# Sigmoid attention, gated FFN, ALiBi softmax attention and FFN, two batches

A Trainium2 kernel in raw Bass, and a series of changes to it. Each change is traced through the code, then its result is given.

`plan()` lays out one list of events that all engines walk in the same order, each acting only on its own part. A unit is one fill of a PSUM pair by the tensor engine, in slot `k % NPAIR` of three; the fill raises `filled`, and the engine named by `who` takes the result and raises `act_took` or `dve_took`. `room` lets the tensor engine refill a slot only when the unit three places earlier has been taken, at the `order` that the plan counted for it. In the softmax attention, max units and their `mt` transposes run ahead of the `exp` units; `pv` accumulates into `aux[half]`, and `otS`, `ot`, `tt` and `wo` carry a finished query tile to the residual. The sync engine moves query stacks into `qs_words`, with `stack_moved` and `max_moved` counting the DMAs.

## The inputs

The reference program's inputs, by name, type and shape:

~~~text
L0_attn_a_x: float32 [2, 1024, 512]
L0_attn_a_bv_q: float32 [4, 128]
L0_attn_a_bv_k: float32 [4, 128]
L0_attn_a_bv_v: float32 [4, 128]
L0_attn_b_Wqkv: float32 [512, 544]
L0_attn_b_Wo: float32 [512, 512]
L0_ffn_weight: float32 [512, 512]
L0_ffn_bias: float32 [512]
L0_ffn_gate_w: float32 [8, 512]
L0_ffn_in_channel_scale: float32 [8, 512]
L0_ffn_out_channel_scale: float32 [8, 512]
~~~

## The kernel

This version passes the check below. Parts that the changes do not touch are left out, as marked.

~~~python
from contextlib import ExitStack
import numpy as np
import concourse.bass as bass
import concourse.mybir as mybir
F32 = mybir.dt.float32
F32R = mybir.dt.float32r
BF16 = mybir.dt.bfloat16
ALU = mybir.AluOpType
ACT = mybir.ActivationFunctionType
AX = mybir.AxisListType
B, T, D = 2, 1024, 512
P = 128
NT = T // P
KT = D // P
CH = 512
NC = T // CH
TPC = CH // P
HA = 4
HB, DH = 32, 16
HP = P // 2
G = HB // 2
GQ = 4
QR = 32
E = 8
EPS = 1e-5
NEG = -1e30
R_SLOPE, R_OFF, R_MAX = 3 * DH, 3 * DH + 2, 3 * DH + 4
R_VALUE = R_SLOPE
NFIX = HP - R_SLOPE
NQS = 3
RS = 64
NPAIR = 3
NPB = 6
WORK = 2 * HA * T + 4 * TPC * CH + KT * CH
NKST = sum(2 * P * (a + 1) for a in range(NT // 2))
LEAD = 4
RATE_PERIOD = 4
MAX_RATE = 3
MOVE_BEHIND = 4
FIRST = 0
TAIL_AT = 52
KEYS_AT = 3
GROUP_ORDER = ("exp", "max", "pv", "exp", "max")
LAG = 2
def plan():
    units, events, count = [], [], {"act": 0, "dve": 0}
    def unit(who, kind, *args):
        count[who] += 1
        units.append(dict(kind=kind, args=args, who=who, order=count[who], k=len(units), slot=len(units) % NPAIR))
        events.append(("unit", units[-1]))
    def step(kind, *args):
        events.append((kind,) + args)
    def norm(b, l, c, stats=TPC):
        for t in range(TPC * (c + 1) - stats, TPC * (c + 1)):
            step("stats", b, l, t)
        step("norm", b, l, c)
    def turn(b, l, c):
        for t in range(TPC * c, TPC * (c + 1), 2):
            unit("act", "turn", b, l, t)
    def outs(b, f, *tiles):
        for t in tiles:
            unit("dve", "out", b, f, t)
            if f == 1 and t % 2 == 1:
                step("store", b, t - 1)
    def head(b):
        norm(b, 0, 0)
        turn(b, 0, 0)
        step("qT", b, 0)
    def sigs(b, m):
        for i in range(0, TPC * (m // HA + 1), 2):
            unit("act", "sig", b, m, i)
    def attn_a(b, first, last, *between):
        between = list(between)
        for m in range(first, last):
            c = m // HA
            for i in range(0, TPC * (c + 1), 2):
                unit("act", "sig", b, m, i)
                if between:
                    between.pop(0)()
            if m >= 1:
                step("weigh", b, m - 1)
# ... lines 82 to 90 left out
    for b in range(B):
# ... lines 92 to 100 left out
        if b == 0:
            unit("dve", "wT", 0, 0)
            unit("dve", "wT", 0, 1)
            step("halves")
        attn_a(b, HA, HA + 1)
        norm(b, 1, 0)
        attn_a(b, HA + 1, HA + 2)
        turn(b, 1, 0)
        unit("dve", "logits", b, 0, 0)
        attn_a(b, HA + 2, HA + 3, lambda: step("soft", b, 0, 0), lambda: unit("act", "rT", b, 0, 0),
               lambda: unit("dve", "ins", b, 0, 0, 0), lambda: unit("dve", "ins", b, 0, 0, 1))
        attn_a(b, HA + 3, NC * HA, *[lambda t=t: outs(b, 0, t) for t in range(TPC)])
        norm(b, 2, 0)
        step("weigh", b, NC * HA - 1)
        norm(b, 1, 1)
        turn(b, 2, 0)
        unit("dve", "q", b, 0, 0)
        turn(b, 1, 1)
        unit("dve", "logits", b, 0, 1)
        unit("dve", "q", b, 0, 1)
        step("soft", b, 0, 1)
        unit("act", "rT", b, 0, 1)
        unit("dve", "ins", b, 0, 1, 0)
        unit("dve", "ins", b, 0, 1, 1)
        unit("dve", "q", b, 0, 2)
        unit("dve", "q", b, 0, 3)
        step("stack", b, 0)
        step("stack", b, 1)
        outs(b, 0, *range(TPC, NT))
        norm(b, 2, 1)
        unit("act", "k", b, 0)
        unit("act", "v", b, 0)
        first, rest = softmax_events()
        def softmax(e):
            if e[0] == "unit":
                unit("act" if e[1] == "exp" else "dve", e[1], b, *e[2:])
                if e[1] == "mt" and e[2] == 1:
                    step("stack", b, 2)
                if e[1] == "mt" and e[2] == MOVE_BEHIND:
                    step("stack", b, 3)
            else:
                step(e[0], b, *e[1:])
        def some(n):
            for e in first[:n]:
                softmax(e)
            del first[:n]
        turn(b, 2, 1)
        for k in range(KT):
            unit("dve", "q", b, 1, k)
            some(FIRST)
        unit("act", "k", b, 1)
        some(FIRST)
        unit("act", "v", b, 1)
        some(len(first))
        tail = [lambda: norm(b, 3, 0), lambda: turn(b, 3, 0), lambda: unit("dve", "logits", b, 1, 0),
                lambda: step("soft", b, 1, 0), lambda: step("stats", b, 3, TPC),
                lambda: unit("act", "rT", b, 1, 0),
                lambda: unit("dve", "ins", b, 1, 0, 0), lambda: unit("dve", "ins", b, 1, 0, 1),
                lambda: outs(b, 1, 0), lambda: outs(b, 1, 1),
                lambda: step("stats", b, 3, TPC + 1), lambda: outs(b, 1, 2), lambda: outs(b, 1, 3)]
        if b + 1 < B:
            tail += [lambda: None, lambda: norm(b + 1, 0, 0), lambda: None,
                     lambda: turn(b + 1, 0, 0), lambda: step("qT", b + 1, 0)]
        group = 0
        for e in rest:
            softmax(e)
            if e[0] == "pv":
                group += 1
                if group > TAIL_AT and tail:
                    tail.pop(0)()
            if e == ("unit", "ot", NT - 1, 1) and b + 1 < B:
                assert not tail
                step("va", b + 1, 0)
                attn_a(b + 1, 0, 1)
        assert not tail
        norm(b, 3, 1, TPC - 2)
        if b + 1 < B:
            attn_a(b + 1, 1, 2)
        turn(b, 3, 1)
        unit("dve", "logits", b, 1, 1)
        step("soft", b, 1, 1)
        if b + 1 < B:
            sigs(b + 1, 2)
        unit("act", "rT", b, 1, 1)
        unit("dve", "ins", b, 1, 1, 0)
        unit("dve", "ins", b, 1, 1, 1)
        if b + 1 < B:
            step("weigh", b + 1, 1)
            sigs(b + 1, 3)
        outs(b, 1, *range(TPC, NT))
    return units, events
def softmax_events():
    groups = [(qt, half, kt) for qt in range(NT) for half in range(2) for kt in range(qt + 1)]
    extra = [[] for _ in groups]
    at, room_left = len(groups), 0
    first = []
    for qt in reversed(range(NT)):
        start = qt * (qt + 1) - LEAD
        if at > start:
            at, room_left = start, MAX_RATE
        us = [("mt", qt)] + [("max", qt, c, g) for c in reversed(range(qt // TPC + 1)) for g in reversed(range(G))]
        for u in us:
            if room_left == 0:
                at, room_left = at - 1, MAX_RATE - (at % RATE_PERIOD == 0)
            (extra[at] if at >= 0 else first).insert(0, ("unit",) + u)
            if u[0] == "max":
                room_left -= 1
    ev = []
    waiting = []
    for n, (qt, half, kt) in enumerate(groups):
        ahead = extra[n]
        waiting.append((qt, half, kt))
        exps = [("unit", "exp", qt, half, kt, gp) for gp in range(2)]
        for what in GROUP_ORDER:
            if what == "exp":
                ev.append(exps.pop(0))
            elif what == "max" and ahead:
                ev.append(ahead.pop(0))
            elif what == "pv" and len(waiting) > LAG:
                q2, h2, k2 = waiting.pop(0)
                ev.append(("pv", q2, h2, k2))
                ev += after(q2, h2, k2)
        ev += ahead
    for q2, h2, k2 in waiting:
        ev.append(("pv", q2, h2, k2))
        ev += after(q2, h2, k2)
    return first, put_off(ev)
def after(qt, half, kt):
    if kt < qt:
        return []
    return [("late", 1, ("unit", "ot", qt, half))] + ([("late", 2, ("unit", "tt", qt)), ("late", 3, ("unit", "wo", qt))] if half == 1 else [])
def put_off(ev):
    out, late = [], []
    for e in ev:
# ... lines 235 to 237 left out
        out.append(e)
        if e[0] == "pv":
            for x in late:
                x[0] -= 1
# ... lines 242 to 244 left out
def build(nc, x_in, bv_q, bv_k, bv_v, wqkv_in, wo_in, w_in, bias_in, gate_in, ics_in, ocs_in, cq_in, ramp_in, out):
    units, events = plan()
    with ExitStack() as ctx:
        def sb(name, shape, dt=F32):
            return ctx.enter_context(nc.sbuf_tensor(name, shape, dt))
        def psum(name, shape, dt=F32):
            return ctx.enter_context(nc.psum_tensor(name, shape, dt))
        def sem(name):
            return ctx.enter_context(nc.semaphore(name))
# ... lines 254 to 257 left out
        with nc.sbuf_tensor("xn", [P, NT, D], F32) as xn:
            pass
        qT_hi = sb("qT_hi", [P, NC, KT, CH], F32R)
        with nc.sbuf_tensor("work", [P, WORK], F32) as work:
            pass
        with nc.sbuf_tensor("before_early", [P, WORK - KT * CH], F32):
            with nc.sbuf_tensor("q_early", [P, KT, CH], F32R) as q_early:
# ... lines 265 to 268 left out
        with nc.sbuf_tensor("signs", [P, 2, KT, D], F32) as signs:
# ... lines 270 to 312 left out
        NQS_WORDS = G * 2 * P
        assert NQS_WORDS == HA * T == 2 * TPC * CH
        def area(at, *shape):
            n = int(np.prod(shape))
            names = "abcd"[:len(shape)]
            v = work[:, at:at + n]
            if len(shape) > 1:
                v = v.rearrange(f"p ({' '.join(names)}) -> p {' '.join(names)}", **dict(zip(names[1:], shape[1:])))
            return v
# ... lines 322 to 400 left out
        def took_at(u):
            return took[u["who"]], u["order"]
        unit_of = {(u["kind"],) + u["args"]: u for u in units}
        def turned(b, l, t):
            return took_at(unit_of["turn", b, l, t - t % 2])
        def norm_T(l, c):
            return xnT_early if (l, c) == (1, 0) else xnT[:, :, c * CH:(c + 1) * CH]
        norm_order = {e[1:]: n for n, e in enumerate(e for e in events if e[0] == "norm")}
        stats_order = {e[1:]: n for n, e in enumerate(e for e in events if e[0] == "stats")}
        def normed(b, l, t):
            return norm_order[b, l, t // TPC] * TPC + t % TPC + 1
        def ffn_index(b, f, c):
            return (2 * b + f) * NC + c
        def tile_index(b, f, t):
            return (2 * b + f) * NT + t
        def last_max(b, qt):
            return unit_of["max", b, qt, qt // TPC, G - 1]
        def last_exp(b, qt):
            return unit_of["exp", b, qt, 1, qt, 1]
        exp_list = {b: [u for u in units if u["kind"] == "exp" and u["args"][0] == b] for b in range(B)}
        exp_index = {u["k"]: n for b in range(B) for n, u in enumerate(exp_list[b])}
        PV_PER = sum(2 * (q + 1) for q in range(NT))
        MASKS = TPC
        def pv_index(b, qt, half, kt):
            return b * PV_PER + qt * (qt + 1) + half * (qt + 1) + kt
        def diag_widths(c, i):
            return max(i * P - c * CH, 0)
        @block.sync
        def _(eng):
            xv = x_in.rearrange("b (t p) d -> b p t d", p=P)
            ov = out.rearrange("b (t p) d -> b p t d", p=P)
            def move_stack(b, a):
                if b == 0 and a == 0:
                    eng.wait_ge(cq_ready, 1)
                eng.wait_ge(*took_at(unit_of["q", b, a // 2, KT - 1]))
                if a >= NQS:
                    eng.wait_ge(filled, last_exp(b, 2 * (a - NQS) + 1)["k"] + 1)
                for j in range(2):
                    r = j * HP + R_SLOPE
                    for i in range(2):
                        at = (2 * i + j) * NFIX
                        eng.dma_start(qs_words[r:r + NFIX, a % NQS, :, i * P:(i + 1) * P],
                                      cq[at:at + NFIX, :, :].bitcast(F32)).then_inc(stack_moved[a], 16)
                lo = a % 2 * 2 * P
                for hh in range(8):
# ... lines 446 to 474 left out
        def _(eng):
# ... lines 476 to 498 left out
            def pad_weights():
                eng.wait_ge(big_loaded, 16 * 11)
                for j in range(2):
                    for part in range(3):
                        eng.tensor_copy(wk[:, :, j, part * DH:(part + 1) * DH], wqkv[:, :, HB * DH:HB * DH + DH]
                                        ).then_inc(pads_ready, 1)
                eng.tensor_copy(wk[:, :, 0, R_VALUE:HP], wqkv[:, :, HB * DH + DH:]).then_inc(pads_ready, 1)
            def after_norm(b, l, c):
                n = norm_order[b, l, c]
                mine = slice(TPC * c, TPC * (c + 1))
                eng.wait_ge(ln_var, n + 1)
                eng.tensor_tensor(rstd[:, mine], ve[:, mine], neghalf[:, mine], ALU.pow).then_inc(ln_rstd, 1)
                for t in range(TPC):
                    tile = TPC * c + t
                    if l in (1, 3):
                        eng.wait_ge(bias_copied, 1)
                        eng.wait_ge(xn_ready, normed(b, l, tile))
                        eng.tensor_tensor(x[:, tile, :], x[:, tile, :], bias_bc[:, :], ALU.add).then_inc(biased, 1)
            def stage_a_values(b, c):
                eng.wait_ge(setup_out, 2)
                if b > 0 and c == 0:
                    eng.wait_ge(pv_done, b * PV_PER)
                for t in range(TPC * c, TPC * (c + 1)):
                    eng.wait_ge(xn_ready, normed(b, 0, t))
                    eng.tensor_tensor(va[:, t, :], xn[:, t, :], vbc[:, :], ALU.mult).then_inc(va_ready, 1)
            def mask(u):
                b, m, i0 = u["args"]
                c = m // HA
                for i in (i0, i0 + 1):
                    if i >= TPC * c:
                        w = diag_widths(c, i)
                        blk = aw[m % 2][:, i, w:w + P]
                        eng.wait_ge(*took_at(u))
                        eng.affine_select(out=blk, in_=blk, compare_op=ALU.is_ge, fill=0.0, base=0,
                                          pattern=[[1, P]], channel_multiplier=-1).then_inc(aw_masked, 1)
            def stack_keys(b, c):
                eng.wait_ge(keys_step, 5 * (b * NC + c + 1))
                eng.wait_ge(biased, NT * (2 * b + 1))
                for a in (2 * c, 2 * c + 1):
                    n_k = 2 * P * (a + 1)
                    for j in range(2):
                        r = j * HP
                        eng.tensor_tensor(kst[a][r:r + HP, j, :], keys[r:r + HP, 0:n_k], ramp[r:r + HP, T - n_k:T],
                                          ALU.add).then_inc(kst_ready, 1)
                eng.wait_ge(kst_ready, b * NT + (c + 1) * NT // 2)
            for e in events:
# ... lines 545 to 550 left out
                elif e[0] == "halves":
                    eng.wait_ge(*took_at(unit_of["wT", 0, 1]))
                    eng.wait_ge(aw_masked, MASKS * HA)
                    eng.memset(kst_all[HP:P, 0, :].bitcast(F32), 0.0).then_inc(halves_zeroed, 1)
# ... lines 555 to 557 left out
                elif e[0] == "unit" and e[1]["kind"] == "sig":
                    mask(e[1])
                elif e[0] == "unit" and e[1]["kind"] == "k":
                    stack_keys(*e[1]["args"])
        @block.scalar
        def _(eng):
# ... lines 564 to 575 left out
                for half in range(2):
                    w = wqkv[:, kt, 0:HB * DH].rearrange("p (m h n) -> p m h n", m=KT, h=2)
                    eng.dma_start(w[:, :, half, :],
                                  wqkv_in[kt * P:(kt + 1) * P, half * D // 2:(half + 1) * D // 2]
                                  .rearrange("p (m n) -> p m n", m=KT)).then_inc(big_loaded, 16)
            eng.dma_start(wqkv[:, :, HB * DH:], wqkv_in.rearrange("(k p) n -> p k n", p=P)[:, :, HB * DH:]
                          ).then_inc(big_loaded, 16)
            eng.dma_start(wo[:, :, :], wo_in.rearrange("(k p) n -> p k n", p=P)).then_inc(big_loaded, 16)
            eng.dma_start(ramp[:, :], ramp_in).then_inc(big_loaded, 16)
            for e in events:
                if e[0] == "sign":
                    eng.wait_ge(w_in_sem, 16)
                    eng.activation(wsg, wraw, ACT.Sign).then_inc(sign_ready, 1)
                if e[0] == "soft":
                    _, b, f, c = e
                    mine = slice(TPC * c, TPC * (c + 1))
                    eng.wait_ge(*took_at(unit_of["logits", b, f, c]))
                    eng.activation(lexp[:, mine, :], lsub[:, mine, :], ACT.Exp).then_inc(exp_ready, 1)
                if e[0] != "unit":
                    continue
                u = e[1]
                kind, args, bank = u["kind"], u["args"], pair[u["slot"]]
                if kind in ("turn", "sig", "rT", "out", "q", "k", "v", "exp"):
                    eng.wait_ge(filled, u["k"] + 1)
                if kind == "turn":
                    _, l, t = args
                    at = t % TPC * P
                    eng.activation(norm_T(l, t // TPC)[:, :, at:at + 2 * P], bank[:, :, :].rearrange("p a (b q) -> p (a b) q", b=2),
                                   ACT.Copy).then_inc(act_took, 1)
                elif kind == "sig":
                    b, m, i = args
                    c = m // HA
                    if m >= 2 and i == 0:
                        eng.wait_ge(av_done, b * HA * NC + m - 1)
                    if i + 1 < TPC * c:
                        eng.activation(aw[m % 2][:, i:i + 2, :], bank[:, :, :], ACT.Sigmoid).then_inc(act_took, 1)
                    else:
                        w0, w1 = diag_widths(c, i), diag_widths(c, i + 1)
                        eng.activation(aw[m % 2][:, i, w0:CH], bank[:, 0, w0:CH], ACT.Sigmoid)
                        eng.activation(aw[m % 2][:, i + 1, w1:CH], bank[:, 1, w1:CH], ACT.Sigmoid).then_inc(act_took, 1)
                elif kind == "rT":
                    c = args[2]
                    eng.activation(rT[:, c * CH:(c + 1) * CH], bank[0:RS, 0, :], ACT.Copy).then_inc(act_took, 1)
                elif kind == "ins":
                    b, f, c, kp = args
                    eng.wait_ge(*took_at(u))
                    if c >= 1 and kp == 0:
                        eng.wait_ge(filled, unit_of["out", b, f, TPC * c - 1]["k"] + 1)
                    eng.activation(h_hi[:, 2 * kp:2 * kp + 2, :], hf[c][:, kp, :, :], ACT.Copy).then_inc(hi_ready, 1)
                elif kind == "out":
                    b, f, t = args
                    if t % TPC >= 2:
                        eng.wait_ge(xf_added, tile_index(b, f, t - 2) + 1)
                    eng.activation(osb[f][t // TPC][:, t % 2, :], bank[:, 1, :], ACT.Copy).then_inc(os_ready, 1)
                elif kind == "q":
                    b, c, k = args
                    eng.activation(qT_hi[:, c, k, :], bank[:, 0, :], ACT.Copy).then_inc(qT_split, 1)
                elif kind == "k":
                    b, c = args
                    if c > 0:
                        eng.wait_ge(filled, unit_of["v", b, c - 1]["k"] + 1)
                        eng.wait_ge(keys_step, 5 * (b * NC + c - 1) + 1)
                    eng.activation(kv, bank[:, 0, :], ACT.Copy).then_inc(act_took, 1)
                elif kind == "v":
                    b, c = args
                    eng.activation(vb[:, TPC * c:TPC * (c + 1), 0:DH],
                                   bank[:, 0, :].rearrange("p (t d) -> p t d", d=P)[:, :, R_VALUE:R_VALUE + DH],
                                   ACT.Copy).then_inc(act_took, 1)
                elif kind == "exp":
                    b, n = args[0], exp_index[u["k"]]
                    if n == KEYS_AT:
                        eng.wait_ge(kst_ready, (b + 1) * NT)
                    if n in (NPB - 2, NPB - 1):
                        eng.wait_ge(stack_moved[0], 16 * 28 * (b + 1))
                        eng.wait_ge(stack_moved[1], 16 * 28 * (b + 1))
                    if n >= NPB:
                        _, qt, half, kt, _ = exp_list[b][n - NPB]["args"]
                        eng.wait_ge(pv_done, pv_index(b, qt, half, kt) + 1)
                    eng.activation(pb[:, n % NPB, :, :], bank[:, :, :], ACT.Exp).then_inc(act_took, 1)
        @block.tensor
        def _(eng):
            def room(u):
                if u["k"] >= NPAIR:
                    eng.wait_ge(*took_at(units[u["k"] - NPAIR]))
            eng.wait_ge(const_ready, 11)
            eng.wait_ge(bind_step, 7)
            eng.transpose(aux[0][:, 0:HA], qks[:, :], ident[0:HA, 0:HA]).then_inc(setup_pe, 1)
            for h in range(HA):
                mm = eng.matmul(aux[1][:, h * P:(h + 1) * P], sel[:, h, :], bnd[:, 2, :], start=True, stop=True)
            mm.then_inc(setup_pe, 1)
            def weigh(b, m):
                c, h = divmod(m, HA)
                n = b * HA * NC + m
                eng.wait_ge(*took_at(unit_of["sig", b, m, TPC * (c + 1) - 2]))
                eng.wait_ge(aw_masked, MASKS * (n + 1))
                eng.wait_ge(va_ready, NT * b + TPC * (c + 1))
                if m >= 2:
                    eng.wait_ge(xa_added, n - 1)
                elif b > 0:
                    eng.wait_ge(ot_ready, 2 * NT * b)
                for t in range(TPC * c, TPC * c + TPC):
                    lo = (t - TPC * c) * P
                    for i in range(t + 1):
                        mm = eng.matmul(aux[n % 2][:, lo:lo + P], aw[m % 2][:, i, lo:lo + P],
                                        va[:, i, h * P:(h + 1) * P], start=(i == 0), stop=(i == t))
                mm.then_inc(av_done, 1)
            def pv(b, qt, half, kt):
                if kt == 0 and qt * 2 + half >= 2:
                    eng.wait_ge(ot_ready, (b * NT + qt) * 2 + half - 1)
                for gp in range(2):
                    u = unit_of["exp", b, qt, half, kt, gp]
                    eng.wait_ge(*took_at(u))
                    for i in range(2):
                        j = 2 * gp + i
                        mm = eng.matmul(aux[half][j * QR:(j + 1) * QR, :], vb[:, kt, :],
                                        pb[:, exp_index[u["k"]] % NPB, i, :], start=(kt == 0), stop=(kt == qt),
                                        tile_position=(0, j * QR))
                mm.then_inc(pv_done, 1)
            for e in events:
                if e[0] == "weigh":
# ... lines 696 to 745 left out
                elif kind == "ins":
                    _, f, c, kp = args
                    eng.wait_ge(*took_at(unit_of["rT", b, f, c]))
                    for i in range(2):
                        k = 2 * kp + i
# ... lines 751 to 772 left out
                elif kind == "v":
                    _, c = args
                    eng.wait_ge(*took_at(unit_of["k", b, c]))
                    for t in range(TPC):
                        mm = eng.transpose(bank[:, 0, t * P:(t + 1) * P], kv[:, t * P:(t + 1) * P], ident[:, :])
# ... lines 778 to 797 left out
                elif kind == "exp":
                    _, qt, half, kt, gp = args
                    g = (2 * half + gp) * GQ
                    eng.wait_ge(max_moved[qt % 2], 16 * 4 * ((b * NT + qt) // 2 + 1))
                    eng.wait_ge(*took_at(unit_of["v", b, NC - 1]))
                    for i in range(2):
                        mm = eng.matmul(bank[:, i, :], kst[qt // 2][:, i, kt * P:(kt + 1) * P],
# ... lines 805 to 811 left out
                elif kind == "ot":
                    _, qt, half = args
                    eng.wait_ge(ot_ready, (b * NT + qt) * 2 + half + 1)
                    for g in range(GQ):
                        mm = eng.transpose(bank[:, 0, g * P:(g + 1) * P], otS[:, half, g * P:(g + 1) * P], ident[:, :])
                elif kind == "tt":
                    _, qt = args
                    eng.wait_ge(*took_at(unit_of["ot", b, qt, 1]))
                    for kt in range(KT):
                        mm = eng.transpose(bank[:, 0, kt * P:(kt + 1) * P], att[:, kt * P:(kt + 1) * P], ident[:, :])
                elif kind == "wo":
                    _, qt = args
                    eng.wait_ge(*took_at(unit_of["tt", b, qt]))
                    for kt in range(KT):
                        mm = eng.matmul(bank[:, 0, :], attT[:, kt * P:(kt + 1) * P], wo[:, kt, :],
                                        start=(kt == 0), stop=(kt == KT - 1))
                mm.then_inc(filled, 1)
        @block.vector
        def _(eng):
# ... lines 831 to 846 left out
            eng.wait_ge(setup_pe, 1)
            eng.tensor_copy(wqk[:, :], aux[0][:, 0:HA]).then_inc(setup_out, 1)
            eng.wait_ge(setup_pe, 2)
            eng.tensor_copy(vbc[:, :], aux[1][:, :]).then_inc(setup_out, 1)
            eng.wait_ge(const_ready, 11)
            eng.tensor_reduce(key_scale[:, 1:2], ident[:, R_VALUE:HP], AX.X, ALU.add).then_inc(key_scale_step, 1)
# ... lines 853 to 855 left out
            def channel_scales():
                eng.wait_ge(scales_loaded, 128)
                eng.tensor_copy(scales[:, :, :], scale_raw).then_inc(scales_step, 1)
                eng.wait_ge(cq_loaded, 16)
                eng.tensor_copy(cq[:, :, :], cq_raw).then_inc(cq_ready, 1)
                eng.wait_ge(scales_step, 1)
                eng.tensor_tensor(scale_lo[QR:RS], scale_raw[QR:RS], scales[QR:RS, :, :].bitcast(F32), ALU.subtract
                                  ).then_inc(scales_step, 1)
                eng.wait_ge(scales_step, 2)
                eng.tensor_copy(scales[QR:RS, :, :], scale_lo[QR:RS]).then_inc(scales_step, 1)
            def tile_ready(b, l, t):
                if l == 0:
                    eng.wait_ge(x_loaded[t // 2], 16 * (b + 1))
                elif l == 1:
                    eng.wait_ge(xa_added, b * HA * NC + HA * (t // TPC + 1))
                elif l == 2:
                    eng.wait_ge(xf_added, tile_index(b, 0, t) + 1)
                else:
                    eng.wait_ge(*took_at(unit_of["wo", b, t]))
            def norm(b, l, c):
                n = norm_order[b, l, c]
                tiles = range(TPC * c, TPC * (c + 1))
                mine = slice(TPC * c, TPC * (c + 1))
                for t in tiles:
                    eng.wait_ge(ln_stats, stats_order[b, l, t] + 1)
                    eng.bn_aggr(mv[:, t, :], st[:, t, :]).then_inc(ln_aggr, 1)
                eng.wait_ge(ln_aggr, (n + 1) * TPC)
                eng.tensor_scalar(ve[:, mine], mv[:, mine, 1], EPS, None, ALU.add).then_inc(ln_var, 1)
                if l == 3:
                    for a in (2 * c, 2 * c + 1):
                        eng.wait_ge(stack_moved[a], 16 * 28 * (b + 1))
                eng.wait_ge(ln_rstd, n + 1)
                for t in tiles:
                    eng.tensor_scalar(xn[:, t, :], x[:, t, :], mv[:, t, 0:1], rstd[:, t:t + 1],
                                      ALU.subtract, ALU.mult).then_inc(xn_ready, 1)
            def route(b, f, c):
                n = ffn_index(b, f, c)
                mine = slice(TPC * c, TPC * (c + 1))
                eng.wait_ge(exp_ready, n + 1)
                eng.tensor_reduce(lsum[:, mine], lexp[:, mine, :], AX.X, ALU.add).then_inc(soft_step, 1)
                eng.wait_ge(soft_step, 6 * n + 2)
                eng.reciprocal(lrec[:, mine], lsum[:, mine]).then_inc(soft_step, 1)
                eng.wait_ge(soft_step, 6 * n + 3)
                eng.tensor_tensor(rt[:, mine, :], lexp[:, mine, :],
                                  lrec[:, mine].unsqueeze(2).to_broadcast([P, TPC, E]), ALU.mult).then_inc(soft_step, 1)
                eng.wait_ge(soft_step, 6 * n + 4)
                eng.tensor_copy(rt_hi[:, mine, :], rt[:, mine, :]).then_inc(rt_split, 1)
                eng.wait_ge(rt_split, n + 1)
                places = rstk[:, mine, :].rearrange("p t (a e) -> p t a e", a=2)
                both = [P, TPC, 2, E]
                hi = rt_hi[:, mine, :].bitcast(F32).unsqueeze(2).to_broadcast(both)
                eng.tensor_copy(places[:, :, :, 0:E], hi).then_inc(soft_step, 1)
                eng.tensor_tensor(places[:, :, :, E:2 * E], rt[:, mine, :].unsqueeze(2).to_broadcast(both), hi,
                                  ALU.subtract).then_inc(soft_step, 1)
            for e in events:
# ... lines 911 to 916 left out
                elif e[0] == "norm":
                    norm(*e[1:])
                elif e[0] == "qT":
                    _, b, c = e
                    eng.wait_ge(*turned(b, 0, TPC * c + TPC - 1))
                    for h in range(HA):
                        eng.tensor_scalar(qT[:, h, c * CH:(c + 1) * CH], xnT[:, h, c * CH:(c + 1) * CH],
                                          wqk[:, h:h + 1], None, ALU.mult).then_inc(qT_ready, 1)
                elif e[0] == "weigh":
                    _, b, m = e
                    c, h = divmod(m, HA)
                    n = b * HA * NC + m
                    xs = x[:, TPC * c:TPC * c + TPC, h * P:(h + 1) * P]
                    eng.wait_ge(av_done, n + 1)
                    eng.tensor_tensor(xs, aux[n % 2][:, :].rearrange("p (t q) -> p t q", q=P), xs, ALU.add
                                      ).then_inc(xa_added, 1)
                elif e[0] == "soft":
                    route(*e[1:])
                elif e[0] == "pv":
                    _, b, qt, half, kt = e
                    if kt == qt:
                        eng.wait_ge(pv_done, pv_index(b, qt, half, kt) + 1)
                        if qt > 0:
                            eng.wait_ge(filled, unit_of["ot", b, qt - 1, half]["k"] + 1)
                        eng.tensor_copy(otS[:, half, :], aux[half][:, :]).then_inc(ot_ready, 1)
                if e[0] != "unit":
                    continue
                u = e[1]
                kind, args, bank = u["kind"], u["args"], pair[u["slot"]]
                b = args[0]
                if kind in ("small", "wT", "logits", "ins", "max", "mt", "ot", "tt", "wo"):
                    eng.wait_ge(filled, u["k"] + 1)
                if kind == "small":
                    eng.tensor_copy(bias_bc[:, :], bank[:, 0, :]).then_inc(bias_copied, 1)
                    eng.tensor_copy(gateT[:, :, :], bank[:, 1, 0:KT * E].rearrange("p (k e) -> p k e", e=E)
                                    ).then_inc(dve_took, 1)
                elif kind == "wT":
                    _, kp = args
                    eng.tensor_copy(wT[:, 2 * kp:2 * kp + 2, :], bank[:, :, :]).then_inc(dve_took, 1)
                elif kind == "logits":
                    _, f, c = args
                    mine = slice(TPC * c, TPC * (c + 1))
                    lg = bank[:, 0, 0:TPC * E].rearrange("p (t e) -> p t e", e=E)
                    eng.tensor_reduce(lmax[:, mine], lg, AX.X, ALU.max).then_inc(soft_step, 1)
                    eng.wait_ge(soft_step, 6 * ffn_index(b, f, c) + 1)
                    eng.tensor_tensor(lsub[:, mine, :], lg, lmax[:, mine].unsqueeze(2).to_broadcast([P, TPC, E]),
                                      ALU.subtract).then_inc(dve_took, 1)
                elif kind == "ins":
                    _, f, c, kp = args
                    if f == 1 and c == 0 and kp == 0:
                        for a in range(NT // 2):
                            eng.wait_ge(stack_moved[a], 16 * 28 * (b + 1))
                    eng.tensor_tensor(hf[c][:, kp, :, :], bank[:, :, :],
                                      norm_T(2 * f + 1, c)[:, 2 * kp:2 * kp + 2, :], ALU.mult).then_inc(dve_took, 1)
                    eng.wait_ge(hi_ready, 2 * ffn_index(b, f, c) + kp + 1)
                    eng.tensor_tensor(h_lo[:, 2 * kp:2 * kp + 2, :], hf[c][:, kp, :, :],
                                      h_hi[:, 2 * kp:2 * kp + 2, :].bitcast(F32), ALU.subtract).then_inc(lo_ready, 1)
                elif kind == "out":
# ... lines 975 to 977 left out
                    eng.wait_ge(os_ready, n + 1)
                    eng.tensor_tensor(o, bank[:, 0, :], o, ALU.mult).then_inc(dve_took, 1)
                    eng.wait_ge(*took_at(u))
                    eng.wait_ge(biased, n + 1)
                    eng.tensor_tensor(x[:, t, :], o, x[:, t, :], ALU.add).then_inc(xf_added, 1)
                elif kind == "q":
                    _, c, k = args
                    eng.wait_ge(qT_split, (b * NC + c) * KT + k + 1)
                    eng.tensor_tensor(qT_lo[c][:, k, :], bank[:, 0, :], qT_hi[:, c, k, :].bitcast(F32), ALU.subtract
                                      ).then_inc(dve_took, 1)
                elif kind == "k":
                    _, c = args
# ... lines 990 to 994 left out
                    for n, r in enumerate((QR, HP + QR)):
                        eng.tensor_copy(kst[-1][r:r + DH, n, cols], keys[r:r + DH, cols]).then_inc(keys_step, 1)
                        eng.wait_ge(keys_step, 5 * (b * NC + c) + 2 * n + 2)
                        eng.tensor_tensor(keys[r:r + DH, cols], keys[r:r + DH, cols],
                                          kst[-1][r:r + DH, n, cols].bitcast(F32), ALU.subtract).then_inc(keys_step, 1)
                elif kind == "max":
                    _, qt, c, g = args
                    w = min(CH, (qt + 1) * P - c * CH)
                    o = mx[:, qt % 2, c, :] if qt >= TPC else nmx[:, qt % 2, :]
                    if 2 <= qt < TPC and g == 0:
                        eng.wait_ge(filled, unit_of["mt", b, qt - 2]["k"] + 1)
                    o = o.rearrange("p (j g) -> p j g", j=2)[:, :, g]
                    eng.tensor_reduce(o, bank[:, :, 0:w], AX.X, ALU.max, negate=True).then_inc(dve_took, 1)
                    if c == qt // TPC and g == G - 1 and qt >= TPC:
                        eng.wait_ge(*took_at(u))
                        eng.wait_ge(filled, unit_of["mt", b, qt - 2]["k"] + 1)
                        eng.tensor_tensor(nmx[:, qt % 2, :], mx[:, qt % 2, 0, :], mx[:, qt % 2, 1, :], ALU.min
                                          ).then_inc(max_ready, 1)
                elif kind == "mt":
                    _, qt = args
                    if qt >= 2 or b > 0:
                        eng.wait_ge(max_moved[qt % 2], 16 * 4 * ((b * NT + qt) // 2))
                    eng.tensor_copy(mT_hi[:, qt % 2, :], bank[0:HB, 0, 0:P]).then_inc(max_split, 1)
                    eng.wait_ge(max_split, b * NT + qt + 1)
                    eng.tensor_tensor(mT_lo[:, qt % 2, :], bank[0:HB, 0, 0:P], mT_hi[:, qt % 2, :].bitcast(F32),
                                      ALU.subtract).then_inc(dve_took, 1)
                elif kind == "ot":
                    _, qt, half = args
                    o = bank[:, 0, :].rearrange("p (h d) -> p h d", d=QR)
                    eng.reciprocal(rec[:, half, :].unsqueeze(2), o[:, :, DH:DH + 1]).then_inc(rec_ready, 1)
                    eng.wait_ge(rec_ready, (b * NT + qt) * 2 + half + 1)
                    if qt > 0 and half == 0:
                        eng.wait_ge(filled, unit_of["tt", b, qt - 1]["k"] + 1)
                    eng.tensor_tensor(att[:, half * D // 2:(half + 1) * D // 2].rearrange("p (h d) -> p h d", d=DH),
                                      o[:, :, 0:DH], rec[:, half, :].unsqueeze(2).to_broadcast([P, HB // 2, DH]),
                                      ALU.mult).then_inc(dve_took, 1)
                elif kind == "tt":
                    _, qt = args
                    if qt > 0:
                        eng.wait_ge(filled, unit_of["wo", b, qt - 1]["k"] + 1)
                    eng.tensor_copy(attT[:, :], bank[:, 0, :]).then_inc(dve_took, 1)
                elif kind == "wo":
                    _, qt = args
                    eng.tensor_tensor(x[:, qt, :], bank[:, 0, :], x[:, qt, :], ALU.add).then_inc(dve_took, 1)
def split12(v):
    hi = (((v.view(np.uint32) + np.uint32(0x800)) >> np.uint32(12)) << np.uint32(12)).view(np.float32)
    return hi, v - hi
def constants():
    base = 2.0 ** (-2.0 ** (-(np.log2(HB) - 3)))
    slope = (base ** np.arange(1, HB + 1, dtype=np.float64)).astype(np.float32)
    cq = np.zeros((2, 2, NFIX, G, P), np.float32)
    ramp = np.zeros((P, T), np.float32)
    for j in range(2):
        for g in range(G):
            half, gp, g4 = g // 8, g // 4 % 2, g % 4
            s = slope[16 * half + 4 * g4 + 2 * gp + j]
            for a in range(2):
                cq[a, j, 0, g, :], cq[a, j, 1, g, :] = split12(np.full(P, s, np.float32))
                off = (-s.astype(np.float64) * (a * P + np.arange(P))).astype(np.float32)
# ... lines 1054 to 1058 left out
_INS = ["L0_attn_a_x", "L0_attn_a_bv_q", "L0_attn_a_bv_k", "L0_attn_a_bv_v", "L0_attn_b_Wqkv", "L0_attn_b_Wo",
        "L0_ffn_weight", "L0_ffn_bias", "L0_ffn_gate_w", "L0_ffn_in_channel_scale", "L0_ffn_out_channel_scale"]
def kernel(**inputs):
    import concourse.bacc as _bacc
    from concourse.bass_utils import run_bass_kernel_spmd as _run
    nc = _bacc.Bacc("TRN2", target_bir_lowering=False, num_devices=1)
    arrays = {f"in_{n}_dram": np.ascontiguousarray(inputs[n]) for n in _INS}
    cq, ramp = constants()
    arrays["slope_rows_dram"], arrays["position_rows_dram"] = cq, ramp
    args = [nc.dram_tensor(n, a.shape, mybir.dt.from_np(a.dtype), kind="ExternalInput").ap() for n, a in arrays.items()]
    out = nc.dram_tensor("out_0_dram", (B, T, D), F32, kind="ExternalOutput").ap()
    build(nc, *args, out)
    r = _run(nc, [arrays], core_ids=[0])
    return r.results[0]["out_0_dram"]
~~~

## The check

Each version is built for the chip and then run in the instruction-level simulator with its race detector on. The run must end, and the outputs must be finite and agree with the reference within bounds. A version can fail by a data race (a PSUM bank conflict among them), a semaphore race, a deadlock, NaN or inf, wrong values, a read of memory that it has not written, or a refusal by the build. The simulator fills memory that was never written with NaN and refuses most reads of bytes that still belong to an earlier tile.

## Change 1, to the kernel above

~~~diff
--- before.py
+++ after.py
@@ -34,8 +34,8 @@
 WORK = 2 * HA * T + 4 * TPC * CH + KT * CH
 NKST = sum(2 * P * (a + 1) for a in range(NT // 2))
 LEAD = 4
-RATE_PERIOD = 4
 MAX_RATE = 3
+THIRD_BEHIND = 1
 MOVE_BEHIND = 4
 FIRST = 0
 TAIL_AT = 52
@@ -133,8 +133,8 @@
         first, rest = softmax_events()
         def softmax(e):
             if e[0] == "unit":
-                unit("act" if e[1] == "exp" else "dve", e[1], b, *e[2:])
-                if e[1] == "mt" and e[2] == 1:
+                unit("act" if e[1] in ("exp", "tt") else "dve", e[1], b, *e[2:])
+                if e[1] == "mt" and e[2] == THIRD_BEHIND:
                     step("stack", b, 2)
                 if e[1] == "mt" and e[2] == MOVE_BEHIND:
                     step("stack", b, 3)
@@ -201,7 +201,7 @@
         us = [("mt", qt)] + [("max", qt, c, g) for c in reversed(range(qt // TPC + 1)) for g in reversed(range(G))]
         for u in us:
             if room_left == 0:
-                at, room_left = at - 1, MAX_RATE - (at % RATE_PERIOD == 0)
+                at, room_left = at - 1, MAX_RATE
             (extra[at] if at >= 0 else first).insert(0, ("unit",) + u)
             if u[0] == "max":
                 room_left -= 1
@@ -591,11 +591,18 @@
                     mine = slice(TPC * c, TPC * (c + 1))
                     eng.wait_ge(*took_at(unit_of["logits", b, f, c]))
                     eng.activation(lexp[:, mine, :], lsub[:, mine, :], ACT.Exp).then_inc(exp_ready, 1)
+                if e[0] == "pv":
+                    _, b, qt, half, kt = e
+                    if kt == qt:
+                        eng.wait_ge(pv_done, pv_index(b, qt, half, kt) + 1)
+                        if qt > 0:
+                            eng.wait_ge(filled, unit_of["ot", b, qt - 1, half]["k"] + 1)
+                        eng.activation(otS[:, half, :], aux[half][:, :], ACT.Copy).then_inc(ot_ready, 1)
                 if e[0] != "unit":
                     continue
                 u = e[1]
                 kind, args, bank = u["kind"], u["args"], pair[u["slot"]]
-                if kind in ("turn", "sig", "rT", "out", "q", "k", "v", "exp"):
+                if kind in ("turn", "sig", "rT", "out", "q", "k", "v", "exp", "tt"):
                     eng.wait_ge(filled, u["k"] + 1)
                 if kind == "turn":
                     _, l, t = args
@@ -641,6 +648,11 @@
                     eng.activation(vb[:, TPC * c:TPC * (c + 1), 0:DH],
                                    bank[:, 0, :].rearrange("p (t d) -> p t d", d=P)[:, :, R_VALUE:R_VALUE + DH],
                                    ACT.Copy).then_inc(act_took, 1)
+                elif kind == "tt":
+                    b, qt = args
+                    if qt > 0:
+                        eng.wait_ge(filled, unit_of["wo", b, qt - 1]["k"] + 1)
+                    eng.activation(attT, bank[:, 0, :], ACT.Copy).then_inc(act_took, 1)
                 elif kind == "exp":
                     b, n = args[0], exp_index[u["k"]]
                     if n == KEYS_AT:
@@ -932,19 +944,12 @@
                                       ).then_inc(xa_added, 1)
                 elif e[0] == "soft":
                     route(*e[1:])
-                elif e[0] == "pv":
-                    _, b, qt, half, kt = e
-                    if kt == qt:
-                        eng.wait_ge(pv_done, pv_index(b, qt, half, kt) + 1)
-                        if qt > 0:
-                            eng.wait_ge(filled, unit_of["ot", b, qt - 1, half]["k"] + 1)
-                        eng.tensor_copy(otS[:, half, :], aux[half][:, :]).then_inc(ot_ready, 1)
                 if e[0] != "unit":
                     continue
                 u = e[1]
                 kind, args, bank = u["kind"], u["args"], pair[u["slot"]]
                 b = args[0]
-                if kind in ("small", "wT", "logits", "ins", "max", "mt", "ot", "tt", "wo"):
+                if kind in ("small", "wT", "logits", "ins", "max", "mt", "ot", "wo"):
                     eng.wait_ge(filled, u["k"] + 1)
                 if kind == "small":
                     eng.tensor_copy(bias_bc[:, :], bank[:, 0, :]).then_inc(bias_copied, 1)
@@ -1028,11 +1033,6 @@
                     eng.tensor_tensor(att[:, half * D // 2:(half + 1) * D // 2].rearrange("p (h d) -> p h d", d=DH),
                                       o[:, :, 0:DH], rec[:, half, :].unsqueeze(2).to_broadcast([P, HB // 2, DH]),
                                       ALU.mult).then_inc(dve_took, 1)
-                elif kind == "tt":
-                    _, qt = args
-                    if qt > 0:
-                        eng.wait_ge(filled, unit_of["wo", b, qt - 1]["k"] + 1)
-                    eng.tensor_copy(attT[:, :], bank[:, 0, :]).then_inc(dve_took, 1)
                 elif kind == "wo":
                     _, qt = args
                     eng.tensor_tensor(x[:, qt, :], bank[:, 0, :], x[:, qt, :], ALU.add).then_inc(dve_took, 1)
~~~

This change moves the `otS` copy and the `tt` unit's `attT` copy from the vector engine to the scalar engine, drops `RATE_PERIOD` so every group may take up to `MAX_RATE` max units, and names `THIRD_BEHIND`. Two things are to be checked: whether every wait on a `tt` unit follows `act_took` in its new order, and whether the scalar engine's `pv_done` and `filled` waits around `otS` can always be met.

`unit("act" if e[1] in ("exp", "tt") else "dve", ...)` draws a `tt` unit's `order` from the counter that `exp` uses. The scalar engine walks `events` in plan order and its `tt` branch ends in one `.then_inc(act_took, 1)`; the vector branch is gone, so `dve_took` skips these units. `room` and the `wo` wait `took_at(unit_of["tt", b, qt])` thus name the count that the copy raises. "tt" stands in the `filled` list, and `attT` is rewritten only behind `wo` of the tile before, which at tile 0 of batch 1 the copy's own `filled` wait covers.

At pv(1,0,1) the scalar engine waits for `pv_done` of 4. With `LAG = 2` that event stands two groups behind its own exps, which the scalar engine has already issued, and the tensor engine's pv asks only for those and for earlier `ot_ready` counts. ot(0,0), put off by one pv, follows pv(0,1,0), two groups earlier. Every such wait points backwards in `events`, so no circle forms.

Without `RATE_PERIOD`, `start = qt * (qt + 1) - LEAD` still puts each `mt` at least four groups before its tile's first `exp`, or in `first`, ahead of every group.

Verdict: it passes the check.

Result: the version passed the check.

## Change 2, on top of change 1

~~~diff
--- before.py
+++ after.py
@@ -133,8 +133,8 @@
         first, rest = softmax_events()
         def softmax(e):
             if e[0] == "unit":
-                unit("act" if e[1] in ("exp", "tt") else "dve", e[1], b, *e[2:])
-                if e[1] == "mt" and e[2] == THIRD_BEHIND:
+                unit("act" if e[1] == "exp" else "dve", e[1], b, *e[2:])
+                if e[1] == "mt" and e[2] == 1:
                     step("stack", b, 2)
                 if e[1] == "mt" and e[2] == MOVE_BEHIND:
                     step("stack", b, 3)
@@ -151,6 +151,8 @@
         unit("act", "k", b, 1)
         some(FIRST)
         unit("act", "v", b, 1)
+        if THIRD_BEHIND < 0:
+            step("stack", b, 2)
         some(len(first))
         tail = [lambda: norm(b, 3, 0), lambda: turn(b, 3, 0), lambda: unit("dve", "logits", b, 1, 0),
                 lambda: step("soft", b, 1, 0), lambda: step("stats", b, 3, TPC),
~~~

This change plans `tt` units as `dve` again while the scalar engine's `tt` branch stays, writes 1 for `THIRD_BEHIND` in the `mt` test, and adds a guarded `stack` step. Two things are to be checked: whether the semaphore that `took_at` names for a `tt` unit is the one its copy increments, and whether `step("stack", b, 2)` is issued exactly once per batch.

`took_at` returns `took[u["who"]], u["order"]`, and `tt` units are now planned as "dve", while the only `tt` copy still ends in `.then_inc(act_took, 1)`. Let tt(0) have order n. The sixth softmax group plans max(3,0,14) as n-1, tt(0), an exp, max(3,0,15) as n+1 and mt(3) as n+2. Nothing raises `dve_took` for tt(0), so after max(3,0,15) it stands at n.

mt(3) transposes what that last max unit completed in `nmx`; `last_max(b, 3)` names it, and its took count is n+1. The only next increment is mt(3)'s own, and the vector engine takes mt(3) behind `eng.wait_ge(filled, u["k"] + 1)`, which the tensor engine grants only by filling mt(3). The tensor and vector engines wait for each other.

`act_took` also gains an unplanned count, but the first `room` it could mislead belongs to max(4,0,0), behind mt(3). As for the stack, 1 equals `THIRD_BEHIND` and the guard is false, so `step("stack", b, 2)` is planned once per batch. The deadlock stands.

Verdict: it deadlocks.

Result: the version deadlocked.

~~~text
DeadlockException: Deadlock detected!
simulate(): machine quiescent with 8 timeline(s) still parked — deadlock:
  Core 0: PE waits for DVE, DVE waits for PE.
  Core 0: PE is stuck at I-3511 (Matmult, kernel.py:811): dve_took (Sem125) is 94 and must be >= 95. DVE I-10100 (TensorTensor, kernel.py:1026) would add 1, but comes 2 instructions after I-10097, where DVE is stuck; 428 more instructions would add to it.
  Core 0: DVE is stuck at I-10097 (EventSemaphore, just before kernel.py:1024): filled (Sem123) is 149 and must be >= 150. PE I-3511 (Matmult, kernel.py:811) would add 1, but PE is stuck at it; 773 more instructions would add to it.
[cut]
~~~

## Change 3, on top of change 1

This one passes the check and is taken as given; later changes start from it.

~~~diff
--- before.py
+++ after.py
@@ -151,6 +151,8 @@
         unit("act", "k", b, 1)
         some(FIRST)
         unit("act", "v", b, 1)
+        if THIRD_BEHIND < 0:
+            step("stack", b, 2)
         some(len(first))
         tail = [lambda: norm(b, 3, 0), lambda: turn(b, 3, 0), lambda: unit("dve", "logits", b, 1, 0),
                 lambda: step("soft", b, 1, 0), lambda: step("stats", b, 3, TPC),
~~~

## Change 4, on top of change 3

~~~diff
--- before.py
+++ after.py
@@ -946,6 +946,13 @@
                                       ).then_inc(xa_added, 1)
                 elif e[0] == "soft":
                     route(*e[1:])
+                elif e[0] == "pv":
+                    _, b, qt, half, kt = e
+                    if kt == qt:
+                        eng.wait_ge(pv_done, pv_index(b, qt, half, kt) + 1)
+                        if qt > 0:
+                            eng.wait_ge(filled, unit_of["ot", b, qt - 1, half]["k"] + 1)
+                        eng.tensor_copy(otS[:, half, :], aux[half][:, :]).then_inc(ot_ready, 1)
                 if e[0] != "unit":
                     continue
                 u = e[1]
~~~

This change adds to the vector engine a `pv` branch that copies `aux[half]` to `otS` and increments `ot_ready`, beside the scalar engine's branch for the same event. Two things are to be checked: whether `ot_ready` rises by exactly what the tensor engine's waits assume, and whether the two engines' accesses to `otS` and `aux[half]` are ordered against each other.

The `ot` unit waits for `ot_ready` of `(b * NT + qt) * 2 + half + 1`, one count per tile and half, 16 per batch. With both engines' branches each finished half adds 2. The wait of 2 for ot(0,1) can be met by the two copies of half 0, before half 1 is copied, and the wait of 1 at pv(1,0,0) by the faster copy while the slower still reads `aux[0]`. The count no longer means what the tensor engine assumes, but those waits come later in the plan than pv(0,0,0).

At pv(0,0,0), `kt == qt`, both engines wait for `pv_done` of `pv_index(b, qt, half, kt) + 1`, which is 1, and `qt > 0` is false, so neither waits for anything else. Both then read `aux[0][:, :]`, 512 fp32 columns that fill one 2 KiB bank, on 128 partitions, and both write the same `otS[:, 0, :]`. No semaphore runs between the two engines here.

A single pv releases both copies together. The Trainium skill's PSUM page counts two engines' reads of one bank and quadrant as a collision, so the first finished half already holds the data race.

Verdict: it fails with a data race.

Result: the version failed with a data race.

~~~text
PsumBankConflict: PSUM bank conflict (core 0): Activation READ(aux0) and the earlier DVE READ(aux0) both use PSUM bank 6, partitions 0-31, and nothing orders them: the earlier instruction is DVE instruction #232 and engine Activation is only synchronized with DVE instructions through #229. Two engines may not access one 2048-byte PSUM bank within the same 32-partition quadrant at the same time, reads included and whether or not their bytes overlap (here partitions 0-127 on DVE and 0-127 on Activation): the bank is one single-ported RAM per partition and the hardware does not arbitrate. On trn2 the NEFF runs to completion and NRT reports TRAINIUM_NC_ERROR_TYPE_PSUM_COLLISION (NRT_EXEC_COMPLETED_WITH_ERR, code 1004), a colliding read can return corrupted data and a colliding Activation or DVE write is mostly dropped; measured for every pairing of a PE write, an Activation read or write and a DVE read or write in one block, clean across quadrants and across banks. Order the two with a semaphore wait, or put them on different banks. (neuron-cc's scheduler fences such pairs, in a pass concourse does not run; Tile serializes the accesses to each PSUM bank.)
[cut]
~~~
